# A change to a kernel

A Trainium2 kernel in raw Bass. Each change is traced through the code before it is run; then its result is given, and at the end why.

## The inputs

From the reference program:

~~~python
kernel_name = 'mk_gnn_preln_d4_gnn_r8_e872c0'
~~~

The reference program's inputs, by name, type and shape:

~~~text
x: float32 [12500, 64]
src: int32 [400000]
dst: int32 [400000]
edge_attr_32: float32 [400000, 32]
L0_gnn_W1: float32 [128, 64]
L0_gnn_b1: float32 [64]
L0_gnn_W2: float32 [64, 64]
L0_gnn_b2: float32 [64]
L1_gnn_W1_l: float32 [64, 128]
L1_gnn_b1: float32 [128]
L1_gnn_W1_r: float32 [64, 128]
L1_gnn_W2_l: float32 [128, 64]
L1_gnn_b2: float32 [64]
L1_gnn_W2_r: float32 [128, 64]
L2_gnn_W1: float32 [96, 128]
L2_gnn_b1: float32 [128]
L2_gnn_W2: float32 [128, 64]
L2_gnn_b2: float32 [64]
L2_gnn_W3: float32 [128, 128]
L2_gnn_b3: float32 [128]
L2_gnn_W4: float32 [128, 64]
L2_gnn_b4: float32 [64]
~~~

## The kernel

This version passes the check below. Parts that the changes do not touch are left out, as marked.

~~~python
import numpy as np
import concourse.bass as bass
from concourse import mybir
from contextlib import ExitStack
F32 = mybir.dt.float32
BF16 = mybir.dt.bfloat16
I32 = mybir.dt.int32
I16 = mybir.dt.int16
U8 = mybir.dt.uint8
F16 = mybir.dt.float16
ALU = mybir.AluOpType
ACT = mybir.ActivationFunctionType
AX = mybir.AxisListType.X
PART = 128
NODES, D = 12500, 64
EDGES, DE = 400000, 32
HID = 128
TILES = EDGES // PART
BLOCKS = -(-NODES // PART)
NODES_PAD = BLOCKS * PART
LAST_ROWS = NODES - (BLOCKS - 1) * PART
SLOT = 4
SLOTS = 4
UNROLL = SLOT * SLOTS
ITERS = -(-(TILES + BLOCKS - 1) // UNROLL)
STEPS = ITERS * UNROLL
SLOT_E = SLOT * PART
PAIRS_E = SLOT_E // 2
MAPPED = -(-STEPS // PART) * PART
MAP_CHUNKS = MAPPED // PART
STEP_COLS = MAPPED + UNROLL
CLERKS = 125
GRAINS = 16
PARTS_G = 15
CH = 7
CHUNKS = BLOCKS // CH
# ... lines 37 to 45 left out
GROUP = 2
SLOT_G = 8
HALF_G = SLOT_G // 2
GROUPS = (ITERS * SLOTS + SLOTS) * SLOT_G
GROUP_CHUNKS = -(-GROUPS // (2 * PART)) * 2
GROUP_COLS = 256
# ... lines 52 to 57 left out
REAL_CHUNKS = NODES_PAD // GROUP // PART
CODE = 4
NO_CODE = 500
BATCH = 4
# ... lines 62 to 64 left out
PER_CLERK = CHUNKS * PARTS_G
TILE_WORDS = 2 * PART + 1
ADJ_BLOCKS = ITERS * SLOTS * SLOT_G * GROUP // PART
HALF_B = BLOCKS // 2
CYCLE = 4 * SLOTS
EVEN = -(-TILES // SLOT)
# ... lines 71 to 90 stand in the diff
NEAR_A_WAIT = 3
MAP_COLS = 416
MAP_MMS = MAPPED // MAP_COLS
def gnn_kernel(nc, A, out):
    ctx = ExitStack()
    with ctx:
        def sb(name, shape, dt=F32, stack=ctx):
            return stack.enter_context(nc.sbuf_tensor(name, shape, dt))
# ... lines 99 to 107 left out
        def S(name):
            name = FINISHED[name][0] if name in FINISHED else OTHER_BRANCH.get(name, name)
            if name not in sems:
                sems[name] = ctx.enter_context(nc.semaphore(name))
            return sems[name]
        def earlier(name):
            return FINISHED[name][1]
        adjacency = [dram(f"adjacency{k}", (ADJ_BLOCKS, PART, COUNT_B[k] * PART), BF16) for k in range(2)]
# ... lines 116 to 130 left out
        P_WORDS = max((BLOCKS + 1) * 3 * D, BLOCKS * 3 * (D + 1)) // 2
# ... lines 132 to 139 stand in the diff
        ident = sb("ident", [PART, PART])
# ... lines 141 to 148 left out
        rows = sb("rows", [PART, SLOTS, SLOT, HID])
# ... lines 150 to 158 left out
        w_e = sb("w_e", [DE, HID])
# ... lines 160 to 175 left out
        ps = ctx.enter_context(nc.psum_tensor("ps", [PART, 8, 512], F32))
        def stage(make):
# ... lines 178 to 193 left out
        def prep_bufs(a):
# ... lines 195 to 198 left out
            return dict(ends=big[:, 0:2 * TILES].bitcast(I32).rearrange("p (k t) -> p k t", k=2), st_idx=a("st_idx", [PART, 2, MAP_CHUNKS], I16),
# ... lines 200 to 209 left out
                        node=spare[:, 0:BATCH * PART].rearrange("p (c e) -> p c e", e=PART),
                        sblk=spare[:, BATCH * PART:2 * BATCH * PART].bitcast(I32).rearrange("p (c e) -> p c e", e=PART),
                        win=xh[:, :, :, :].rearrange("p k g f -> p (k g f)").bitcast(I32).rearrange("p (c k e) -> p c k e", k=2, e=PART))
        def l0_bufs(a):
            part = PARTS_G * (PART + BLOCKS)
# ... lines 215 to 234 left out
        TURN = dict(hc=rows_w[:, 0:PART].rearrange("p (b f) -> p b f", b=2), hT=rows_w[0:D + 1, PART:3 * PART],
                    rst=rows_w[:, 3 * PART:5 * PART].rearrange("p (b f) -> p b f", b=2),
                    sums=rows_w[:, 5 * PART:6 * PART].rearrange("p (b f) -> p b f", b=2),
# ... lines 238 to 245 left out
        def l2_loop_bufs(a):
            return dict(oh=a("oh2", [PART, SLOTS, SLOT, PART]), ea=a("ea", [DE, SLOTS, SLOT, PART]),
                        act=a("act2", [PART, SLOTS, SLOT, HID]))
# ... lines 249 to 256 stand in the diff
                    gT=node_w(2 * strip_words + 8 * HID + 2, 2 * PART),
                    squares=node_w(2 * strip_words + 10 * HID + 2, 2 * D).rearrange("p (b f) -> p b f", b=2),
                    pieces=big[:, 0:(BLOCKS + 1) * HID].bitcast(BF16).rearrange("p (g w) -> p g w", w=2 * HID)[:, :, 0:3 * D])
# ... lines 260 to 271 left out
        with ExitStack() as l2_stack:
            kept = lambda name, shape, dt=F32: sb(name, shape, dt, l2_stack)
            l3_sums = kept("l3_sums", [PART, BLOCKS, D])
# ... lines 275 to 283 stand in the diff
            _, (bad,) = nc.values_load_multi_w_load_instructions(bad_row[0:1, 0:1], engines=[eng.engine], min_val=0,
                                                                 max_val=GROUPS + PART * (EVEN + HALF_B))
            return bad
# ... lines 287 to 341 stand in the diff
                         ).then_inc(S("out_stored"), 16)
# ... lines 343 to 345 left out
        def _(sp):
            sp.dma_start(MP["ends"][:, :, :], A["tile_ends"].unsqueeze(0).to_broadcast([PART, 2, TILES])).then_inc(S("ends_spread"), 16)
            sp.dma_start(MP["first"][:, :], A["grains"]).then_inc(S("grains_loaded"), 16)
            sp.dma_start(x_sb[:, 0:BLOCKS - 1, :],
                         A["x"][0:(BLOCKS - 1) * PART, :].rearrange(blocked, p=PART)).then_inc(S("x_loaded"), 16)
            sp.wait_ge(S("x_zeroed"), 1)
            sp.dma_start(x_sb[0:LAST_ROWS, BLOCKS - 1, :], A["x"][(BLOCKS - 1) * PART:, :]).then_inc(S("x_loaded"), 16)
# ... lines 353 to 459 left out
            def adjacency_blocks(layer):
                used = DENSE[layer] * 2 * BLOCKS
                def half(b, k, first):
# ... lines 463 to 469 left out
                if layer == "l1b":
                    sp.wait_ge(S("piece"), 4 * 2 * CHUNKS)
                    sp.dma_start(edges, A["edges_T"].rearrange("k p t -> p k t")).then_inc(S("ends_spread"), 16)
# ... lines 473 to 475 left out
            def attributes(i, s):
# ... lines 477 to 479 left out
                if not isinstance(i, int) or i:
                    sp.wait_ge(S("l2_pre"), i * SLOTS + (s + 1 - SLOTS))
                for k in range(SLOT):
                    sp.dma_start(L2E["ea"][:, s, k, :], A["edge_attr_T"][bass.ds(tiles[k], 1), :, :]
# ... lines 484 to 533 stand in the diff
                with sp.Fori(0, CHUNKS) as c:
# ... lines 535 to 652 left out
        def _(act):
# ... lines 654 to 768 left out
                    nc.scalar.dma_start(L2E["ea"][:, s, k, :], A["edge_attr_T"][bass.ds(tiles[k], 1), :, :]
                                        .rearrange("o f e -> (o f) e")).then_inc(S(f"l2_ea{s}"), 16)
# ... lines 771 to 785 left out
            with act.If(bad == 0):
# ... lines 787 to 814 left out
                def slot(c, j):
                    if not isinstance(c, int) or c * CYCLE + j < EVEN:
                        relu2(c * CYCLE + j, j % SLOTS, c * (CYCLE // SLOTS) + j // SLOTS)
                def node(p, j):
                    if j == 2:
                        act.wait_ge(S("l2_mT"), p + 2)
                        act.wait_ge(S("l2_g"), p + 1)
                        nc.scalar.copy(NODE["mT"], ps[:, 6, 0:2 * PART])
                        nc.scalar.copy(NODE["hT"], ps[0:D + 1, 6, 2 * PART:]).then_inc(S("l2_mT_out"), 1)
                    if j == 4:
                        act.wait_ge(S("l2_g"), p + 2)
                        act.wait_ge(S("l2_out"), p + 1)
                        nc.scalar.activation(NODE["gT"], ps[:, 7, 0:2 * PART], ACT.Relu, bias=b3_col[:, :]).then_inc(S("l2_gT"), 1)
                    if j == 8:
# ... lines 829 to 837 stand in the diff
                                        x_sb[:, bass.ds(i * 2, 2), :]).then_inc(S("out_stored"), 16)
                act.wait_ge(S("l3_x"), HALF_B)
                nc.scalar.dma_start(out[(BLOCKS - 2) * PART:(BLOCKS - 1) * PART, :], x_sb[:, BLOCKS - 2, :]).then_inc(S("out_stored"), 16)
                nc.scalar.dma_start(out[(BLOCKS - 1) * PART:, :], x_sb[0:LAST_ROWS, BLOCKS - 1, :]).then_inc(S("out_stored"), 16)
                act.wait_ge(S("out_stored"), 16 * (HALF_B + 1))
# ... lines 843 to 898 left out
        def _(dve):
            chain = [0, 0]
            def link(ins):
                chain[0] += 1
                ins.then_inc(S("dve_chain"), 1)
                dve.wait_ge(S("dve_chain"), chain[0])
# ... lines 905 to 937 left out
            junk = h_sb[:, :, :].rearrange("p g f -> p (g f)")
            link(vec.tensor_scalar(junk[:, 0:TILES], MP["ends"][:, 0, :], MP["cols"][:, 1:2], 0.0, ALU.is_lt, ALU.add,
                                   accum_out=MP["cols"][:, 2:3]))
            link(vec.tensor_scalar(junk[:, TILES:2 * TILES], MP["ends"][:, 1, :], MP["cols"][:, 0:1], 0.0, ALU.is_lt, ALU.add,
# ... lines 942 to 953 stand in the diff
            for k, shift in enumerate((-1.0, -1.0 - PART, PART - 1.0)):
# ... lines 955 to 957 left out
            vec.tensor_tensor(MP["cols"][:, 6:7], MP["cols"][:, 3:4], MP["cols"][:, 5:6], ALU.subtract).then_inc(S("block_cols"), 1)
# ... lines 959 to 1004 left out
                link(vec.tensor_tensor_scan(MP["before"][:, 1:], MP["ones"][:, 0:BLOCKS], ps[:, 6, 0:BLOCKS], 0.0, ALU.mult, ALU.add))
# ... lines 1006 to 1036 left out
            def one_hot(out_ap, source, i, s):
                for k in range(SLOT):
                    ins = vec.tensor_scalar(out_ap[:, k, :], iota_f[:, :], source[:, bass.ds(i * UNROLL + s * SLOT + k, 1)],
                                            None, ALU.is_equal)
                return ins
# ... lines 1042 to 1185 left out
            link(vec.tensor_scalar(GRP["slot"][:, :], GRP["last_i"][:, :], PART.bit_length() - 1, None, ALU.logical_shift_right))
            link(vec.scalar_tensor_tensor(GRP["in_tile"][:, :], GRP["slot"][:, :], -float(PART), last, ALU.mult, ALU.add))
            link(vec.tensor_tensor(last, GRP["slot"][:, :], step_of[:, :], ALU.subtract))
# ... lines 1189 to 1193 left out
            link(vec.tensor_scalar(GRP["slot"][:, :], GRP["last_i"][:, :], 2, None, ALU.logical_shift_right))
            link(vec.scalar_tensor_tensor(last, last, 2.0, second, ALU.mult, ALU.add))
            link(vec.scalar_tensor_tensor(last, GRP["slot"][:, :], float(2 * SLOT * PART - 2 * SLOT), last, ALU.mult, ALU.add))
# ... lines 1197 to 1307 left out
                    vec.tensor_reduce(PAIR["sums"][:, b, :], ps[:, b, 0:3 * (D + 1)].rearrange("p (k f) -> p f k", k=3), AX, ALU.add
                                      ).then_inc(S("adj_summed"), 1)
# ... lines 1310 to 1330 left out
                    vec.tensor_reduce(TURN["sums"][:, b, :], ps[:, b, 0:3 * D].rearrange("p (k f) -> p f k", k=3), AX, ALU.add
                                      ).then_inc(S("adj_summed"), 1)
                dve.wait_ge(S("adj_summed"), i * 2 + (DENSE["l1b"] * BLOCKS + 2))
                vec.tensor_tensor(TURN["sums"], TURN["sums"], broadcast(deg_inv[:, pair], [PART, 2, D]), ALU.mult).then_inc(S("l2_pair"), 1)
                vec.tensor_tensor(x, x, h_sb[:, pair, :], ALU.add).then_inc(S("l2_pair"), 1)
                dve.wait_ge(S("l2_pair"), i * 9 + 2)
                vec.tensor_tensor(x, x, TURN["sums"], ALU.add).then_inc(S("l2_pair"), 1)
# ... lines 1338 to 1357 left out
            def join2(n, s, i):
                dve.wait_ge(S(f"l2_rows{s}"), i * (16 * SLOT) + 16 * SLOT)
                dve.wait_ge(S("l2_pre"), n + 1)
                flat = lambda t: t.rearrange("p k f -> p (k f)")
                vec.tensor_tensor(flat(L2E["act"][:, s, :, :]), ps[:, s % 2, :], flat(rows[:, s, :, :]), ALU.add
                                  ).then_inc(S("l2_joined"), 1)
# ... lines 1364 to 1397 left out
            with dve.If(bad == 0):
# ... lines 1399 to 1425 left out
                update_pair(1)
# ... lines 1427 to 1433 stand in the diff
                link(vec.memset(rel_st[:, TILES:EVEN_COLS + SLOT * SLOTS], -1.0))
                update_pair(2)
                link(vec.memset(big[:, 0:ACC_WORDS], 0.0))
                with dve.Fori(3, HALF_B) as i:
                    update_pair(i)
                dve.sem_inc(S("r_ready"), 1)
# ... lines 1440 to 1484 stand in the diff
                    reduced(w, k)
# ... lines 1486 to 1496 stand in the diff
                    wide = [PART, 2, D]
# ... lines 1498 to 1500 left out
                    if j == 0:
# ... lines 1502 to 1504 left out
                        vec.tensor_copy(NODE["hi"][:, :, D:D + 1], has_edge[:, pair].unsqueeze(2)).then_inc(S("l2_nodes"), 1)
# ... lines 1506 to 1512 left out
                    if j == 7:
# ... lines 1514 to 1516 left out
                        vec.tensor_reduce(norm[1], NODE["squares"], AX, ALU.add).then_inc(S("l3_variance"), 1)
# ... lines 1518 to 1521 left out
                    if j == 10:
                        piece = [NODE["pieces"][:, pair, k * D:(k + 1) * D] for k in range(3)]
                        then(vec.tensor_copy(piece[0], h), 9)
# ... lines 1525 to 1535 stand in the diff
                    x = x_sb[:, pair, :]
                    dve.wait_ge(S("l3_sum"), w + 1)
                    vec.tensor_tensor(x, x, L2N["sums"][:, pair, :], ALU.add).then_inc(S("l3_sum"), 1)
                    reduced(w, k % 2)
                    dve.wait_ge(S("l3_sum"), w + 2)
                    dve.wait_ge(S("l3_part"), w + 3)
# ... lines 1542 to 1552 stand in the diff
                sums1 = acc(D + 1)
# ... lines 1554 to 1572 left out
                mean, wide = broadcast(small[:, 0, :], [PART, BLOCKS, D]), [PART, BLOCKS, D]
# ... lines 1574 to 1626 left out
        def _(pe):
# ... lines 1628 to 1847 left out
            def pre2(n, s, i, loads=SLOT):
                pe.wait_ge(S(f"l2_ea{s}"), i * (16 * loads) + 16 * loads)
                if not isinstance(n, int) or n >= 2:
                    pe.wait_ge(S("l2_joined"), n - 1)
                for k in range(SLOT):
                    ins = mm(ps[:, s % 2, k * HID:(k + 1) * HID], L2E["ea"][:, s, k, :], w_e[:, :], start=True, stop=True)
                ins.then_inc(S("l2_pre"), 1)
# ... lines 1855 to 1889 left out
            with pe.If(bad == 0):
                block_sums("l1a", D + 1, (hidden_turn, hidden, hidden_out))
                block_sums("l1b", D, (source_turn, source_out))
                pe.wait_ge(S("r_staged"), HALF_B)
# ... lines 1894 to 1937 stand in the diff
                        pe.wait_ge(S("l2_mT_out"), p + 1)
                        for k in range(2):
                            nc.tensor.transpose(turned(PART, 6, k), NODE["m"][:, k, :], ident[:, :])
                        for k in range(2):
                            ins = nc.tensor.transpose(turned(D + 1, 6, 2 + k), NODE["hi"][:, k, :], ident[:, :])
                        ins.then_inc(S("l2_mT"), 1)
                    if j == 3:
                        pe.wait_ge(S("l2_mT_out"), p + 2)
                        pe.wait_ge(S("l2_x"), p + 1)
                        pe.wait_ge(S("l2_gT"), p + 1)
                        mm(ps[:, 7, 0:2 * PART], w_fold[:, :], NODE["mT"], start=True, stop=False)
                        mm(ps[:, 7, 0:2 * PART], w3_h[:, :], NODE["hT"], start=False, stop=True).then_inc(S("l2_g"), 1)
                    if j == 5:
                        pe.wait_ge(S("l2_gT"), p + 2)
                        for k in range(2):
                            ins = mm(ps[:, 7, 2 * PART + k * D:2 * PART + (k + 1) * D], NODE["gT"][:, k * PART:(k + 1) * PART], w4[:, :],
                                     start=True, stop=True)
                        ins.then_inc(S("l2_out"), 1)
                cycles(pe, slot, node, unit)
# ... lines 1957 to 1971 stand in the diff
                pe.wait_ge(S("sum_added"), STEPS)
# ... lines 1973 to 2020 left out
_INS = ["x", "dst", "L0_gnn_W1", "L0_gnn_b1", "L0_gnn_W2", "L0_gnn_b2", "L1_gnn_W1_l", "L1_gnn_b1", "L1_gnn_W1_r",
        "L1_gnn_W2_l", "L1_gnn_b2", "L1_gnn_W2_r", "L2_gnn_W1", "L2_gnn_b1", "L2_gnn_W2", "L2_gnn_b2", "L2_gnn_W3", "L2_gnn_b3",
        "L2_gnn_W4", "L2_gnn_b4"]
def kernel(**inputs):
# ... lines 2025 to 2027 left out
    arrays = {name: np.ascontiguousarray(inputs[name]) for name in _INS}
    arrays["edge_attr_T"] = np.ascontiguousarray(
        np.asarray(inputs["edge_attr_32"]).reshape(TILES, PART, DE).transpose(0, 2, 1))
    src, dst = (np.asarray(inputs[name]) for name in ("src", "dst"))
    tiles = np.concatenate([np.full(1, -1, dst.dtype), dst])
# ... lines 2033 to 2039 stand in the diff
    grains[0:EDGES // GRAINS] = dst[::GRAINS]
    arrays["grains"] = grains.reshape(CLERKS, PER_CLERK)
# ... lines 2042 to 2050 left out
~~~

## The check

Each version is built for the chip and then run in the instruction-level simulator with its race detector on. The run must end, and the outputs must be finite and agree with the reference within bounds. A version can fail by a data race, a semaphore race, a deadlock, NaN or inf, wrong values, a read of memory that it has not written, or a refusal by the build. The simulator fills memory that was never written with NaN and refuses most reads of bytes that still belong to an earlier tile.

## Change 1, to the kernel above

~~~diff
--- before.py
+++ after.py
@@ -71,20 +71,25 @@
 EVEN_COLS = -(-EVEN // SLOTS) * UNROLL
 CYCLES = EVEN // CYCLE
 LEFT = EVEN - CYCLES * CYCLE
-LAG = CYCLE // 2
-NODE_STAGES = 11
-NODE_FROM = 2
-SRC_G = 7
-SPAN = 7
-UNITS = BLOCKS // SPAN
-DENSE_FROM = 6
+PAIRS = EVEN // 2
+PAIR_COLS = EVEN_COLS // (2 * SLOT)
+PAIR_T = 2 * SLOT
+CYCLE_P = CYCLE // 2
+NODE_AT = (6, 7, 9, 9, 11, 11, 13, 13, 13, 15, 15)
+LAG = NODE_AT[0]
+SRC_G = 14
+SPAN = SRC_G // 2
+UNITS = HALF_B // SPAN
+DENSE_FROM = SPAN + 1
 LOOPED = (CYCLES - DENSE_FROM) // SPAN
-SPAN_BLOCKS = 2 * SRC_G
-STRIPS = 7
-FIRST_B = (0, 4 * SPAN_BLOCKS)
-COUNT_B = (4 * SPAN_BLOCKS, BLOCKS - 4 * SPAN_BLOCKS)
-TAIL_UNITS = BLOCKS - UNITS
-TAIL_STATIC = TAIL_UNITS - 6 * STRIPS
+MORE = CYCLES - DENSE_FROM - LOOPED * SPAN
+FIRST_B = (0, 4 * SRC_G)
+COUNT_B = (4 * SRC_G, BLOCKS - 4 * SRC_G)
+TAIL_FIRST = LOOPED * HALF_B + (MORE + 1) * UNITS
+TAIL_LEFT = HALF_B - (MORE + 1) * UNITS
+TAIL_UNITS = TAIL_LEFT + HALF_B
+STRIPS = 4
+TAIL_STATIC = 2 * STRIPS
 DONE_TILE = SLOT * (CYCLE + LAG - 2)
 NEAR_EARLY = 34
 NEAR_LOOPED = BLOCKS - NEAR_EARLY
@@ -132,8 +137,8 @@
         big = sb("big", [PART, ACC_WORDS + P_WORDS])
         src_st = sb("src_st", [PART, STEP_COLS], I16)
         rel_st = sb("rel_st", [PART, STEP_COLS], I16)
-        block_row = sb("block_row", [1, STEP_COLS], I16)
-        tile_row = sb("tile_row", [PART, STEP_COLS], I16)
+        maps = sb("maps", [PART, 2 * STEP_COLS], I16)
+        block_row, tile_row = maps[0:1, 0:STEP_COLS], maps[:, STEP_COLS:]
         last_row = sb("last_row", [PART, BLOCKS], I32)
         iota_hot = sb("iota_hot", [PART, HOT], F16)
         bad_row = sb("bad_row", [1, 4], I32)
@@ -249,8 +254,8 @@
         def l2_part_bufs(a):
             return dict(part=a("l3_part", [PART, 2, 2, D]), norm=a("node_norm", [PART, 4, 2]), spare=a("node_spare", [PART, 2, D]))
         node_w = lambda at, words: big[:, (BLOCKS + 1) * HID + at:(BLOCKS + 1) * HID + at + words]
-        strip_words = 2 * SRC_G * PART // 2
-        NODE = dict(strip=node_w(0, 2 * strip_words).bitcast(BF16).rearrange("p (b o h j) -> p b o h j", b=2, o=2, j=PART),
+        strip_words = SRC_G * PART // 2
+        NODE = dict(strip=node_w(0, 2 * strip_words).bitcast(BF16).rearrange("p (o h j) -> p o h j", o=2, j=PART),
                     m=node_w(2 * strip_words, 2 * HID).rearrange("p (b f) -> p b f", b=2),
                     hi=node_w(2 * strip_words + 2 * HID, 2 * (D + 1)).rearrange("p (b f) -> p b f", b=2),
                     mT=node_w(2 * strip_words + 4 * HID + 2, 2 * PART), hT=node_w(2 * strip_words + 6 * HID + 2, 2 * PART)[0:D + 1, :],
@@ -275,9 +280,12 @@
             tail_strips = stage(lambda a: a("tail_strips", [PART, STRIPS - 2, 2, SRC_G, PART], BF16))
             L2E, L2N = l2_loop_bufs(kept), l2_part_bufs(kept)
         L2N["sums"] = l3_sums
-        strips = [tail_strips[:, k, :, :, :] for k in range(STRIPS - 2)] + [NODE["strip"][:, k, :, :, :] for k in range(2)]
+        strips = [NODE["strip"], maps[:, 0:2 * SRC_G * PART].bitcast(BF16).rearrange("p (o h j) -> p o h j", o=2, j=PART)
+                  ] + [tail_strips[:, k, :, :, :] for k in range(STRIPS - 2)]
         edges = big[:, 0:2 * EVEN_COLS].bitcast(I32).rearrange("p (k t) -> p k t", k=2)
-        masks = tile_row[:, 0:4 * EVEN_COLS // SLOT].bitcast(F32).rearrange("p (k n) -> p k n", k=2)
+        masks_at = 2 * SRC_G * PART
+        masks = maps[:, masks_at:masks_at + 4 * PAIR_COLS].bitcast(F32).rearrange("p (k n) -> p k n", k=2)
+        pair_block = maps[0:1, masks_at + 4 * PAIR_COLS:masks_at + 5 * PAIR_COLS]
         L3 = dict(sums=rows[:, 0, 0, :].rearrange("p (b f) -> p b f", b=2))
         def bad_groups(eng):
             eng.wait_ge(S("bad_known"), 1)
@@ -287,55 +295,41 @@
         block = ctx.enter_context(nc.Block())
         NORMS = ("l0", "l2")
         DENSE = {"l1a": 0, "l1b": 1, "l3": 2}
-        def node_at(node, c, j):
-            if j >= LAG:
-                node(c - 1, j - LAG)
-            elif j < NODE_STAGES - LAG:
-                node(c - 2, j + LAG)
-        def cycles(eng, slot, node, unit, spans=((0, LOOPED),)):
+        def nodes_at(node, p, j):
+            for stage, at in enumerate(NODE_AT):
+                if at == j:
+                    node(p, stage)
+        def cycles(eng, slot, node, unit, spans=((0, LOOPED),), after=lambda c, j: None):
+            def step(c, j, dense=None):
+                slot(c, j)
+                if dense:
+                    unit(dense[0], dense[1], j, dense[2])
+                after(c, j)
+                nodes_at(node, c - 1, j)
             for j in range(CYCLE):
-                slot(1, j)
-                if j >= LAG:
-                    node(0, j - LAG)
-            with eng.Fori(NODE_FROM, DENSE_FROM) as c:
+                step(1, j)
+            with eng.Fori(2, DENSE_FROM) as c:
                 for j in range(CYCLE):
-                    slot(c, j)
-                    node_at(node, c, j)
+                    step(c, j)
             for first, last in spans:
                 with eng.Fori(first, last) as g:
-                    with eng.Fori(0, SPAN // 2) as i:
+                    with eng.Fori(0, SPAN) as i:
                         for j in range(CYCLE):
-                            slot(g * SPAN + i + DENSE_FROM, j)
-                            unit(g, i, j, 0, first)
-                            node_at(node, g * SPAN + i + DENSE_FROM, j)
-                    for j in range(CYCLE):
-                        slot(g * SPAN + (SPAN // 2 + DENSE_FROM), j)
-                        unit(g, SPAN // 2, j, 1, first)
-                        node_at(node, g * SPAN + (SPAN // 2 + DENSE_FROM), j)
-                    with eng.Fori(SPAN // 2 + 1, SPAN) as i:
-                        for j in range(CYCLE):
-                            slot(g * SPAN + i + DENSE_FROM, j)
-                            unit(g, i, j, 2, first)
-                            node_at(node, g * SPAN + i + DENSE_FROM, j)
+                            step(g * SPAN + i + DENSE_FROM, j, (g, i, first))
+            with eng.Fori(0, MORE) as i:
+                for j in range(CYCLE):
+                    step(i + (LOOPED * SPAN + DENSE_FROM), j, (LOOPED, i, LOOPED))
             for j in range(CYCLE):
-                slot(CYCLES, j)
-                unit(LOOPED, 0, j, 0, LOOPED)
-                node_at(node, CYCLES, j)
-        def unit_of(g, i, n, part):
-            w = g * BLOCKS + i * UNITS + n
-            if part == 0 or (part == 1 and n < UNITS // 2):
-                return w, g * 2, i * UNITS + n
-            return w, g * 2 + 1, i * UNITS + (n - BLOCKS // 2)
+                step(CYCLES, j, (LOOPED, MORE, LOOPED))
+        def unit_of(g, i, u):
+            return g * HALF_B + i * UNITS + u, i * UNITS + u
         def tail_unit(t):
-            w, v = t + (LOOPED * BLOCKS + UNITS), t + UNITS
-            if isinstance(t, int) and v < BLOCKS // 2:
-                return w, LOOPED * 2, v
-            return w, LOOPED * 2 + 1, t + (UNITS - BLOCKS // 2)
-        def tail_node(node, t):
-            if t < NODE_STAGES - LAG:
-                node(HALF_B - 2, t + LAG)
-            elif t < 2 * NODE_STAGES - LAG:
-                node(HALF_B - 1, t - (NODE_STAGES - LAG))
+            if isinstance(t, int) and t < TAIL_LEFT:
+                return t + TAIL_FIRST, LOOPED, t + (HALF_B - TAIL_LEFT)
+            return t + TAIL_FIRST, LOOPED + 1, t - TAIL_LEFT
+        def tail_nodes(node, t):
+            for j in range(2 * t, 2 * t + 2):
+                nodes_at(node, HALF_B - 1, j + NODE_AT[0])
         def finish(sp):
             sp.wait_ge(S("result"), 1)
             sp.dma_start(out[0:(BLOCKS - 1) * PART, :].rearrange(blocked, p=PART), x_sb[:, 0:BLOCKS - 1, :]
@@ -484,50 +478,49 @@
                                  .rearrange("o f e -> (o f) e")).then_inc(S(f"l2_ea{s}"), 16)
             bad = bad_groups(sp)
             with sp.If(bad == 0):
-                sp.dma_start(masks[:, 0, :].bitcast(I32), A["slot_first"].unsqueeze(0).to_broadcast([PART, EVEN_COLS // SLOT])
+                sp.dma_start(masks[:, 0, :].bitcast(I32), A["pair_first"].unsqueeze(0).to_broadcast([PART, PAIR_COLS])
                              ).then_inc(S("ends_spread"), 16)
                 adjacency_blocks("l1a")
                 adjacency_blocks("l1b")
                 sp.wait_ge(S("r_ready"), 3)
-                def even_attributes(n, s):
-                    if not isinstance(n, int) or n >= SLOTS:
-                        sp.wait_ge(S("l2_pre"), n + (1 - SLOTS))
-                    count = SLOT if not isinstance(n, int) else min(SLOT, TILES - n * SLOT)
-                    sp.dma_start(L2E["ea"][:, s, 0:count, :], A["edge_attr_T"][bass.ds(n * SLOT, count), :, :].rearrange("t f e -> f t e")
-                                 ).then_inc(S(f"l2_ea{s}"), 16)
-                for n in range(SLOTS):
-                    even_attributes(n, n)
-                with sp.Fori(1, CYCLE // SLOTS) as i:
-                    for s in range(SLOTS):
-                        even_attributes(i * SLOTS + s, s)
+                def pair_attributes(q, b, i):
+                    if not isinstance(q, int) or q >= 2:
+                        sp.wait_ge(S("l2_pre"), q * 2 - 2)
+                    count = PAIR_T if not isinstance(q, int) else min(PAIR_T, TILES - q * PAIR_T)
+                    sp.dma_start(L2E["ea"][:, 2 * b:2 * b + 2, :, :].rearrange("f s t e -> f (s t) e")[:, 0:count, :],
+                                 A["edge_attr_T"][bass.ds(q * PAIR_T, count), :, :].rearrange("t f e -> f t e")
+                                 ).then_inc(S(f"l2_ea{b}"), 16)
+                for q in range(CYCLE_P):
+                    pair_attributes(q, q % 2, q // 2)
                 def slot(c, j):
-                    if not isinstance(c, int) or c * CYCLE + j < EVEN:
-                        even_attributes(c * CYCLE + j, j % SLOTS)
-                def strip(g, i, j, part, first):
-                    n, half = j - 2, int(first * SPAN_BLOCKS >= FIRST_B[1])
-                    if 0 <= n < UNITS:
-                        w, group, v = unit_of(g, i, n, part)
-                        sp.wait_ge(S("l3_unit"), w + 1)
-                        load_strip(NODE["strip"][:, n % 2, :, :, :], half, group, v).then_inc(S(f"l3_strip{n % 2}"), 16)
-                def load_strip(strip, half, group, v):
+                    if j % 2 == 0 and (not isinstance(c, int) or c * CYCLE_P + j // 2 < PAIRS):
+                        pair_attributes(c * CYCLE_P + j // 2, j // 2 % 2, c * (CYCLE_P // 2) + j // 4)
+                def load_strip(strip, group, v, half):
                     return sp.dma_start(strip.rearrange("p o h j -> p o (h j)"),
-                                        adjacency[half][bass.ds(v * 2, 2), :, bass.ds((group - FIRST_B[half] // SRC_G) * (SRC_G * PART), SRC_G * PART)]
+                                        adjacency[half][bass.ds(v * 2, 2), :, bass.ds(group * (SRC_G * PART) - FIRST_B[half] * PART, SRC_G * PART)]
                                         .rearrange("o p f -> p o f"))
-                edge = FIRST_B[1] // SPAN_BLOCKS
+                def strip(g, i, j, first):
+                    u = j // 2 - 1
+                    if j % 2 == 0 and 0 <= u < UNITS:
+                        w, v = unit_of(g, i, u)
+                        sp.wait_ge(S("l3_unit"), w + (2 if u == 0 else 0 if u == 1 else 1))
+                        load_strip(strips[u % 2], g, v, int(first * SRC_G >= FIRST_B[1])).then_inc(S(f"l3_strip{u % 2}"), 16)
+                edge = FIRST_B[1] // SRC_G
                 cycles(sp, slot, lambda p, j: None, strip, ((0, edge), (edge, LOOPED)))
-                sp.wait_ge(S("l2_added"), 2 * EVEN)
                 def last_strip(t, k):
                     w, group, v = tail_unit(t)
                     if not isinstance(t, int) or t >= STRIPS:
                         sp.wait_ge(S("l3_unit"), w + (3 - STRIPS))
-                    elif t >= STRIPS - 2:
-                        sp.wait_ge(S("l3_unit"), LOOPED * BLOCKS + UNITS + (t - STRIPS) + 3)
-                    load_strip(strips[k], 1, group, v).then_inc(S(f"l3_last{k}"), 16)
+                    elif t < 2:
+                        sp.wait_ge(S("l3_unit"), w + 2 - 2 * t)
+                    else:
+                        sp.wait_ge(S("l2_added"), 2 * PAIRS)
+                    load_strip(strips[k], group, v, 1).then_inc(S(f"l3_last{k}"), 16)
                 for t in range(TAIL_STATIC):
                     last_strip(t, t % STRIPS)
-                with sp.Fori(0, (TAIL_UNITS - TAIL_STATIC) // (2 * STRIPS)) as i:
-                    for k in range(2 * STRIPS):
-                        last_strip(i * (2 * STRIPS) + (TAIL_STATIC + k), k % STRIPS)
+                with sp.Fori(0, (TAIL_UNITS - TAIL_STATIC) // STRIPS) as i:
+                    for k in range(STRIPS):
+                        last_strip(i * STRIPS + (TAIL_STATIC + k), k)
             with sp.Else():
                 sp.wait_ge(S("sum_nodes"), 1)
                 sp.dma_start(h1_table.rearrange(blocked, p=PART), h_sb[:, :, :]).then_inc(S("sum_table"), 16)
@@ -829,9 +822,9 @@
                         act.wait_ge(S("l3_variance"), p + 1)
                         nc.scalar.activation(L2N["norm"][:, 2, :], L2N["norm"][:, 1, :], ACT.Sqrt, bias=eps_t[:, :],
                                              scale=1.0 / D).then_inc(S("l3_deviation"), 1)
-                cycles(act, slot, node, lambda g, i, j, part, first: None)
+                cycles(act, slot, node, lambda g, i, j, first: None)
                 for t in range(TAIL_STATIC):
-                    tail_node(node, t)
+                    tail_nodes(node, t)
                 with act.Fori(0, HALF_B - 1) as i:
                     act.wait_ge(S("l3_x"), i + 1)
                     nc.scalar.dma_start(out[bass.ds(i * (2 * PART), 2 * PART), :].rearrange(blocked, p=PART),
@@ -942,12 +935,13 @@
                                    accum_out=MP["cols"][:, 3:4]))
             link(vec.tensor_tensor(MP["cols"][:, 4:5], MP["cols"][:, 2:3], MP["cols"][:, 3:4], ALU.subtract))
             vec.tensor_scalar(MP["cols"][:, 4:5], MP["cols"][:, 4:5], 0.0, None, ALU.max).then_inc(S("block_cols"), 1)
-            whole = TILES // SLOT
-            link(vec.tensor_tensor(junk[:, 0:whole], MP["ends"][:, 1, SLOT - 1:whole * SLOT:SLOT], MP["ends"][:, 0, 0:whole * SLOT:SLOT], ALU.subtract))
-            vec.tensor_tensor(junk[:, whole:EVEN], MP["ends"][:, 1, TILES - 1:TILES], MP["ends"][:, 0, TILES - 1:TILES], ALU.subtract)
+            whole = TILES // PAIR_T
+            link(vec.tensor_tensor(junk[:, 0:whole], MP["ends"][:, 1, PAIR_T - 1:whole * PAIR_T:PAIR_T],
+                                   MP["ends"][:, 0, 0:whole * PAIR_T:PAIR_T], ALU.subtract))
+            vec.tensor_tensor(junk[:, whole:PAIRS], MP["ends"][:, 1, TILES - 1:TILES], MP["ends"][:, 0, whole * PAIR_T:whole * PAIR_T + 1], ALU.subtract)
             link(vec.tensor_scalar(GRP["after"][:, :], iota_f[:, 0:HALF_B - 1], float(2 * PART), float(2 * PART), ALU.mult, ALU.add))
             link(vec.tensor_tensor(GRP["after"][:, :], MP["ends"][:, 0, DONE_TILE:TILES:SLOT * CYCLE], GRP["after"][:, :], ALU.is_lt))
-            link(vec.tensor_scalar(junk[:, EVEN:2 * EVEN], junk[:, 0:EVEN], float(PART), 0.0, ALU.is_ge, ALU.add, accum_out=GRP["wide"][:, 0:1]))
+            link(vec.tensor_scalar(junk[:, PAIRS:2 * PAIRS], junk[:, 0:PAIRS], float(PART), 0.0, ALU.is_ge, ALU.add, accum_out=GRP["wide"][:, 0:1]))
             link(vec.tensor_reduce(GRP["wide"][:, 1:2], GRP["after"][:, :], AX, ALU.add))
             link(vec.tensor_tensor(GRP["late"][:, :], GRP["wide"][:, 0:1], GRP["wide"][:, 1:2], ALU.add))
             link(vec.tensor_scalar(MP["twice"][:, :], iota_f[:, :], 2.0, None, ALU.mult))
@@ -1427,7 +1421,7 @@
                 link(vec.scalar_tensor_tensor(rel_st[:, 0:EVEN_COLS], src, -float(PART), dst, ALU.mult, ALU.add))
                 first, block = masks[:, 0, :], masks[:, 1, :]
                 link(vec.tensor_scalar(block.bitcast(I32), first.bitcast(I32), PART.bit_length() - 1, None, ALU.logical_shift_right))
-                vec.tensor_copy(block_row[0:1, 0:EVEN_COLS // SLOT], block[0:1, :].bitcast(I32))
+                vec.tensor_copy(pair_block, block[0:1, :].bitcast(I32))
                 link(vec.scalar_tensor_tensor(first, block.bitcast(I32), -float(PART), first.bitcast(I32), ALU.mult, ALU.add))
                 link(vec.tensor_scalar(block, first, iota_p[:, :], None, ALU.is_gt))
                 link(vec.tensor_scalar(first, first, iota_p[:, :], None, ALU.is_le))
@@ -1440,45 +1434,49 @@
                 dve.wait_ge(S("r_ready"), 3)
                 dve.sem_inc(S("l3_part"), 2)
                 dve.sem_inc(S("l2_x"), 1)
-                def add_even(m, s):
+                def add_pair(p, b):
                     _, (got,) = nc.values_load_multi_w_load_instructions(
-                        block_row[0:1, bass.ds(m, 1)], engines=[dve.engine], min_val=0, max_val=BLOCKS - 1,
+                        pair_block[:, bass.ds(p, 1)], engines=[dve.engine], min_val=0, max_val=BLOCKS - 1,
                         skip_runtime_bounds_check_because="a block of a destination")
-                    dve.wait_ge(S("l2_sum"), m + 1)
-                    if not isinstance(m, int) or m:
-                        dve.wait_ge(S("l2_added"), m * 2)
+                    dve.wait_ge(S("l2_sum"), p + 1)
+                    if not isinstance(p, int) or p:
+                        dve.wait_ge(S("l2_added"), p * 2)
                     for k in range(2):
                         target = acc(HID)[:, bass.ds(got + k, 1), :].rearrange("p o f -> p (o f)")
-                        vec.scalar_tensor_tensor(target, ps[:, 4 + s % 2, 0:HID], masks[:, k, bass.ds(m, 1)], target, ALU.mult, ALU.add
+                        vec.scalar_tensor_tensor(target, ps[:, 4 + b, 6 * D:6 * D + HID], masks[:, k, bass.ds(p, 1)], target, ALU.mult, ALU.add
                                                  ).then_inc(S("l2_added"), 1)
-                def gather_even(m, s, i):
-                    add_even(m, s)
-                    if isinstance(m, int) and m + SLOTS >= EVEN:
-                        return
-                    one_hot(L2E["oh"][:, s, :, :], rel_st, i + 1, s).then_inc(S("l2_oh"), 1)
-                for s in range(SLOTS):
-                    one_hot(L2E["oh"][:, s, :, :], rel_st, 0, s).then_inc(S("l2_oh"), 1)
-                for s in range(SLOTS):
-                    join2(s, s, 0)
-                dve.wait_ge(S("l2_cleared"), 1)
-                gather_even(0, 0, 0)
-                with dve.Fori(1, CYCLE // SLOTS) as i:
-                    for s in range(SLOTS):
-                        join2(i * SLOTS + s, s, i)
-                        gather_even(i * SLOTS + (s - 3), (s - 3) % SLOTS, i + (s - 3) // SLOTS)
+                def join_pair(q, c, j):
+                    if not isinstance(q, int) or q >= 2:
+                        dve.wait_ge(S("l2_sum"), q - 1)
+                    for k in range(2):
+                        n, s = q * 2 + k, (j + k) % SLOTS
+                        dve.wait_ge(S(f"l2_rows{s}"), c * (16 * CYCLE) + (j // SLOTS + 1) * (16 * SLOT))
+                        dve.wait_ge(S("l2_pre"), n + 1)
+                        vec.tensor_tensor(L2E["act"][:, s, :, :].rearrange("p k f -> p (k f)"), ps[:, s, :],
+                                          rows[:, s, :, :].rearrange("p k f -> p (k f)"), ALU.add).then_inc(S("l2_joined"), 1)
+                    for k in range(2):
+                        s = (j + k) % SLOTS
+                        ins = one_hot(L2E["oh"][:, s, :, :], rel_st, c * (CYCLE // SLOTS) + j // SLOTS, s)
+                    ins.then_inc(S("l2_oh"), 1)
                 def slot(c, j):
-                    i, s = c * (CYCLE // SLOTS) + j // SLOTS, j % SLOTS
-                    if not isinstance(c, int) or c * CYCLE + j < EVEN:
-                        join2(c * CYCLE + j, s, i)
-                    if not isinstance(c, int) or c * CYCLE + j - 3 < EVEN:
-                        gather_even(c * CYCLE + (j - 3), (s - 3) % SLOTS, i + (s - 3) // SLOTS)
+                    if j % 2 == 0 and (not isinstance(c, int) or c * CYCLE_P + j // 2 < PAIRS):
+                        join_pair(c * CYCLE_P + j // 2, c, j)
                     if isinstance(c, int) and c == 1 and j < CHUNKS:
                         ins = vec.memset(L2N["sums"][:, j * CH:(j + 1) * CH, :], 0.0)
                         if j == CHUNKS - 1:
                             ins.then_inc(S("l3_sum"), 1)
+                def added(c, j):
+                    p = c * CYCLE_P + (j // 2 - 2)
+                    if isinstance(p, int) and p == 0 and j % 2 == 0:
+                        dve.wait_ge(S("l2_cleared"), 1)
+                    if j % 2 == 0 and (not isinstance(p, int) or p >= 0):
+                        add_pair(p, (j // 2 + 1) % 2)
+                for j in range(CYCLE):
+                    slot(0, j)
+                    added(0, j)
                 def reduced(w, k):
                     dve.wait_ge(S("l3_unit"), w + 3)
-                    vec.tensor_reduce(L2N["part"][:, k, :, :], ps[:, 2 + k, 0:6 * D].rearrange("p (o k f) -> p o f k", o=2, k=3), AX, ALU.add
+                    vec.tensor_reduce(L2N["part"][:, k, :, :], ps[:, 4 + k, 0:6 * D].rearrange("p (o k f) -> p o f k", o=2, k=3), AX, ALU.add
                                       ).then_inc(S("l3_part"), 1)
                 def totalled(w, k, v):
                     dve.wait_ge(S("l3_sum"), w + 1)
@@ -1486,11 +1484,11 @@
                     total = L2N["sums"][:, bass.ds(v * 2, 2), :]
                     dve.wait_ge(S("l3_part"), w + 3)
                     vec.tensor_tensor(total, total, L2N["part"][:, k, :, :], ALU.add).then_inc(S("l3_sum"), 1)
-                def summed(g, i, j, part, first):
-                    n = j - 1
-                    if 0 <= n < UNITS:
-                        w, group, v = unit_of(g, i, n, part)
-                        totalled(w, n % 2, v)
+                def summed(g, i, j, first):
+                    u = j // 2 - 1
+                    if j % 2 == 0 and 0 <= u < UNITS:
+                        w, v = unit_of(g, i, u)
+                        totalled(w, u % 2, v)
                 def node(p, j):
                     pair = bass.ds(p * 2, 2)
                     x, h, norm = x_sb[:, pair, :], h_sb[:, pair, :], [L2N["norm"][:, k, :] for k in range(4)]
@@ -1525,11 +1523,12 @@
                         then(vec.tensor_tensor(L2N["spare"][:, :, :], h, piece[0], ALU.subtract), 10)
                         then(vec.tensor_copy(piece[1], L2N["spare"][:, :, :]), 11)
                         vec.tensor_tensor(piece[2], L2N["spare"][:, :, :], piece[1], ALU.subtract).then_inc(S("l3_pair"), 1)
-                cycles(dve, slot, node, summed)
-                slot(CYCLES + 1, 0)
+                cycles(dve, slot, node, summed, after=added)
+                added(CYCLES + 1, 0)
+                dve.wait_ge(S("l2_added"), 2 * PAIRS)
                 def last_unit(t, k):
                     w, group, v = tail_unit(t)
-                    if isinstance(t, int) and group == 2 * LOOPED:
+                    if group == LOOPED:
                         totalled(w, k % 2, v)
                         return
                     pair, done = bass.ds(v * 2, 2), v + 1
@@ -1542,11 +1541,11 @@
                     vec.tensor_tensor(x, x, L2N["part"][:, k % 2, :, :], ALU.add).then_inc(S("l3_x"), 1)
                     dve.wait_ge(S("l3_x"), done)
                 for t in range(TAIL_STATIC):
-                    tail_node(node, t)
+                    tail_nodes(node, t)
                     last_unit(t, t)
-                with dve.Fori(0, (TAIL_UNITS - TAIL_STATIC) // (2 * STRIPS)) as i:
-                    for k in range(2 * STRIPS):
-                        last_unit(i * (2 * STRIPS) + (TAIL_STATIC + k), k)
+                with dve.Fori(0, (TAIL_UNITS - TAIL_STATIC) // STRIPS) as i:
+                    for k in range(STRIPS):
+                        last_unit(i * STRIPS + (TAIL_STATIC + k), k)
             chain[0] = chain[1]
             with dve.Else():
                 sums("l1a", D + 1)
@@ -1894,44 +1893,52 @@
                 for name in ("l2_mT", "l2_g", "l2_out"):
                     pe.sem_inc(S(name), 1)
                 pe.sem_inc(S("l3_unit"), 2)
-                def sum_even(m, s):
-                    pe.wait_ge(S("l2_relu"), m + 1)
-                    pe.wait_ge(S("l2_oh"), m + 1)
-                    if not isinstance(m, int) or m >= 2:
-                        pe.wait_ge(S("l2_added"), (m - 1) * 2)
-                    for k in range(SLOT):
-                        ins = mm(ps[:, 4 + s % 2, 0:HID], L2E["oh"][:, s, k, :], L2E["act"][:, s, k, :], start=k == 0, stop=k == SLOT - 1)
+                def pre_pair(q, c, j):
+                    pe.wait_ge(S(f"l2_ea{j // 2 % 2}"), c * (8 * CYCLE_P) + (j // 4 + 1) * 16)
+                    if not isinstance(q, int) or q >= 2:
+                        pe.wait_ge(S("l2_joined"), q * 2 - 2)
+                    for s in range(j % SLOTS, j % SLOTS + 2):
+                        for k in range(SLOT):
+                            ins = mm(ps[:, s, k * HID:(k + 1) * HID], L2E["ea"][:, s, k, :], w_e[:, :], start=True, stop=True)
+                        ins.then_inc(S("l2_pre"), 1)
+                def sum_pair(p, j, b):
+                    pe.wait_ge(S("l2_relu"), p * 2 + 2)
+                    pe.wait_ge(S("l2_oh"), p + 1)
+                    if not isinstance(p, int) or p >= 2:
+                        pe.wait_ge(S("l2_added"), p * 2 - 2)
+                    for s in range(j % SLOTS, j % SLOTS + 2):
+                        for k in range(SLOT):
+                            ins = mm(ps[:, 4 + b, 6 * D:6 * D + HID], L2E["oh"][:, s, k, :], L2E["act"][:, s, k, :],
+                                     start=s == j % SLOTS and k == 0, stop=s != j % SLOTS and k == SLOT - 1)
                     ins.then_inc(S("l2_sum"), 1)
-                for n in range(2 * SLOTS):
-                    pre2(n, n % SLOTS, n // SLOTS, 1)
-                    if n >= 2:
-                        sum_even(n - 2, (n - 2) % SLOTS)
-                with pe.Fori(2, CYCLE // SLOTS) as i:
-                    for s in range(SLOTS):
-                        pre2(i * SLOTS + s, s, i, 1)
-                        sum_even(i * SLOTS + (s - 2), (s - 2) % SLOTS)
                 def slot(c, j):
-                    if not isinstance(c, int) or c * CYCLE + j < EVEN:
-                        pre2(c * CYCLE + j, j % SLOTS, c * (CYCLE // SLOTS) + j // SLOTS, 1)
-                    if not isinstance(c, int) or c * CYCLE + j - 2 < EVEN:
-                        sum_even(c * CYCLE + (j - 2), (j - 2) % SLOTS)
-                def node_unit(k, w, strip, group):
-                    pe.wait_ge(S("l3_part"), w + 1)
-                    for o in range(2):
-                        for h in range(SRC_G):
-                            ins = mm(ps[:, 2 + k, o * 3 * D:(o + 1) * 3 * D], strip[:, o, h, :],
-                                     NODE["pieces"][:, bass.ds(group * SRC_G + h, 1), :].rearrange("p o w -> p (o w)"),
-                                     start=h == 0, stop=h == SRC_G - 1)
-                    ins.then_inc(S("l3_unit"), 1)
-                def unit(g, i, j, part, first):
-                    if j < UNITS:
-                        w, group, v = unit_of(g, i, j, part)
-                        pe.wait_ge(S(f"l3_strip{j % 2}"), g * (8 * BLOCKS) + i * (8 * UNITS) + (j // 2 + 1) * 16)
-                        if part == 0 or (part == 1 and j < UNITS // 2):
-                            pe.wait_ge(S("l3_pair"), g * SPAN + (SRC_G + 1) // 2)
+                    q = c * CYCLE_P + j // 2
+                    if j % 2 == 0:
+                        if not isinstance(q, int) or q >= 1:
+                            sum_pair(q - 1, (j - 2) % CYCLE, j // 2 % 2)
+                    elif not isinstance(q, int) or q + 1 < PAIRS:
+                        pre_pair(q + 1, c + (j + 1) // CYCLE, (j + 1) % CYCLE)
+                pre_pair(0, 0, 0)
+                for j in range(CYCLE):
+                    slot(0, j)
+                def unit_half(o, b, strip, group):
+                    for h in range(SRC_G):
+                        ins = mm(ps[:, 4 + b, o * 3 * D:(o + 1) * 3 * D], strip[:, o, h, :],
+                                 NODE["pieces"][:, bass.ds(group * SRC_G + h, 1), :].rearrange("p o w -> p (o w)"),
+                                 start=h == 0, stop=h == SRC_G - 1)
+                    return ins
+                def unit(g, i, j, first):
+                    u, b = j // 2, j // 2 % 2
+                    if u < UNITS:
+                        w, v = unit_of(g, i, u)
+                        if j % 2 == 0:
+                            count = 4 - b
+                            pe.wait_ge(S(f"l3_strip{b}"), g * (count * 16 * SPAN) + i * (count * 16) + (u // 2 + 1) * 16)
+                            pe.wait_ge(S("l3_pair"), g * SPAN + SPAN)
+                            pe.wait_ge(S("l3_part"), w + (2 if u == 0 else 1))
+                            unit_half(0, b, strips[b], g)
                         else:
-                            pe.wait_ge(S("l3_pair"), g * SPAN + SPAN)
-                        node_unit(j % 2, w, NODE["strip"][:, j % 2, :, :, :], group)
+                            unit_half(1, b, strips[b], g).then_inc(S("l3_unit"), 1)
                 def node(p, j):
                     if j == 1:
                         pe.wait_ge(S("l2_nodes"), p + 1)
@@ -1957,15 +1964,19 @@
                 def last_unit(t, k, count):
                     w, group, v = tail_unit(t)
                     pe.wait_ge(S(f"l3_last{k % STRIPS}"), count)
-                    node_unit(k % 2, w, strips[k % STRIPS], group)
+                    if isinstance(t, int) and t < 2:
+                        pe.wait_ge(S("l2_added"), 2 * (PAIRS - 1 + t))
+                    pe.wait_ge(S("l3_part"), w + (2 if isinstance(t, int) and t == 0 else 1))
+                    unit_half(0, k % 2, strips[k % STRIPS], group)
+                    unit_half(1, k % 2, strips[k % STRIPS], group).then_inc(S("l3_unit"), 1)
                 for t in range(TAIL_STATIC):
-                    if t == BLOCKS // 2 - UNITS:
+                    if t == TAIL_LEFT:
                         pe.wait_ge(S("l3_pair"), HALF_B)
                     last_unit(t, t, (t // STRIPS + 1) * 16)
-                    tail_node(node, t)
-                with pe.Fori(0, (TAIL_UNITS - TAIL_STATIC) // (2 * STRIPS)) as i:
-                    for k in range(2 * STRIPS):
-                        last_unit(i * (2 * STRIPS) + (TAIL_STATIC + k), k, i * 32 + (TAIL_STATIC // STRIPS + k // STRIPS + 1) * 16)
+                    tail_nodes(node, t)
+                with pe.Fori(0, (TAIL_UNITS - TAIL_STATIC) // STRIPS) as i:
+                    for k in range(STRIPS):
+                        last_unit(i * STRIPS + (TAIL_STATIC + k), k, i * 16 + (TAIL_STATIC // STRIPS + 1) * 16)
             with pe.Else():
                 pe.wait_ge(S("sum_nodes"), 1)
                 sums("l1a", D + 1)
@@ -2033,7 +2044,7 @@
     spread = np.zeros((2, EVEN_COLS * PART), dst.dtype)
     spread[0, 0:EDGES], spread[1, 0:EDGES] = src, dst
     arrays["edges_T"] = np.ascontiguousarray(spread.reshape(2, EVEN_COLS, PART).transpose(0, 2, 1))
-    arrays["slot_first"] = np.ascontiguousarray(spread[1, ::SLOT_E])
+    arrays["pair_first"] = np.ascontiguousarray(spread[1, ::2 * SLOT_E])
     arrays["tile_ends"] = np.ascontiguousarray(dst.reshape(TILES, PART)[:, [0, PART - 1]].T)
     arrays["tile_table"] = np.concatenate([src.reshape(TILES, PART), tiles[:-1].reshape(TILES, PART)[:, 0:1], dst.reshape(TILES, PART)], axis=1)
     grains = np.full(CLERKS * PER_CLERK, NOWHERE, dst.dtype)
~~~

### Trace

1. Hunks in order.
- Constants: pairs of slots, NODE_AT, SRC_G 7→14, STRIPS 7→4, tail counts.
- `block_row` and `tile_row` become views of one `maps`.
- NODE["strip"] becomes one 14-block strip; `strips[1]`, `masks` and `pair_block` move into `maps`.
- `cycles`, `nodes_at`, `unit_of` and the tail helpers are rewritten.
- SP: one edge DMA per pair on l2_ea0/1, and new strip waits.
- ACT: tail node calls.
- DVE: width test per pair, `join_pair`, `add_pair`, reductions from banks 4/5.
- PE: `pre_pair` in banks 0-3, `sum_pair` in columns 384-511 of banks 4/5, units in columns 0-383 of the same banks.
- Host: `pair_first`.

2. Numbers. TILES 3125, BLOCKS 98, HALF_B 49, EVEN 782, EVEN_COLS 3136, PAIRS 391, PAIR_COLS 392, CYCLES 48, LAG 6, SPAN 7, UNITS 7, DENSE_FROM 8, LOOPED 5, MORE 5. TAIL_FIRST = 245+42 = 287, TAIL_LEFT 7, TAIL_UNITS 56, TAIL_STATIC 8. 287+56 = 343 = 7 groups × 49, and (56-8)/4 = 12 is whole. FIRST_B/COUNT_B keep (0,56)/(56,42), and the edge is group 4.

3. Space. MAPPED is 3328 and STEP_COLS 3344, so `maps` has 6688 columns. Strip 1 takes 0..3584, masks 3584..5152 (784 fp32, aligned), pair_block 5152..5544. It fits. The masks and pair_block fall in tile_row columns 240..2200, inside the old masks range 0..3136, whose earlier users were already finished. Strip 1 is first loaded in cycle 8, long after the map phase. NODE's strip is 1792 words = 3584 bf16 = 2·14·128, with neighbours unmoved. tail_strips shrinks from 17920 to 14336 bytes.

4. Edge attributes. Pair q waits `q * 2 - 2` on l2_pre, which is pair q-2 finished, the previous owner of that half. PE waits `c * (8 * CYCLE_P) + (j // 4 + 1) * 16`: four DMAs per cycle per semaphore, 64 per cycle, correct. At j=15 the arguments are (c+1, 0), also correct. The last q is 390: count min(8, 5) = 5, leaving old finite data whose one-hot is zero through the -1 memset.

5. PE/DVE start. pre(0); j=1 pre(1); j=2 sum(0) into bank 5; j=3 pre(2), needing l2_joined 2. DVE joins 0 and 1, then join 2 needs l2_sum 1 and l2_pre 6, both issued by PE j=3. `added(0,4)` takes p=0 and b=(2+1)%2=1, bank 5, matching. sum(2) at j=6 needs l2_added 2, supplied there. l2_rows for c, j is 256c + 64(j//4+1), the old i·64+64. No cycle of waits appears.

6. Do sums and units in one bank break accumulation? At even j PE runs sum_pair, eight matmuls, to its stop; then half 0 of the unit; half 1 follows at odd j. All go to bank 4+(j//2)%2, one group after another, and the next even j uses the other bank. A start clears bits, not data, as the Trainium skill's PSUM page states, so finished columns survive.

7. Can DVE read bank 4+b while PE writes the unit there? DVE at j=2u+2 executes `summed`, waiting l3_unit w+3, before `added`, so both reads follow half 1. PE next writes that bank at j=2u+4, where sum_pair waits for pair 8c+u-1 to be added. DVE issues that add after `totalled` has waited l3_part w+3, so the reduction is complete too. For u=0 the previous unit in bank 4 is u=6, w-1; `w + 2` on l3_part covers it. With u=7 absent, the add at the next j=0 reads bank 5 while PE writes bank 4. The bank conflict is excluded.

8. Strips. u=0 waits w+2 (w-1 consumed), u=1 waits w (w-3 consumed), others w+1 (w-2). The initial 2 matches. Strip semaphores gain 4 or 3 DMAs per cycle, `count = 4 - b`, including i=MORE. Each load waits for its predecessor's use, so no two share a semaphore in flight.

9. Pieces. Group g needs 7g+7 pairs. Pair 7g+6 finishes at j=15 of cycle 7g+7, and group g starts in cycle 7g+8. PE there first needs the adds and joins of DVE j=14, already issued. Inside the node pipeline, DVE stage 6 at 13 needs PE stage 5 at 11, which needs ACT 4 at 11 and PE 3 at 9. DVE 9 at 15 needs ACT 8 at 13, whose relu needs the join at j=12. All run forward.

10. Early node reads. Stage 0 of pair c-1 runs at j=6, just after pair 8c+1 is added. DONE_TILE = 80 = pair 10, and the slice has 48 entries = HALF_B-1. The margin is 16 tiles, 2048 edges, against a deviation near 316 if destinations are uniform. Is the last add visible to stage 0? Lines 1502-1504 are left out. If no wait sits there, pair 8c+1 begins about 8 tiles past the boundary, so it touches later blocks, while pair 8c was waited for by `p * 2`. A hidden wait with an old slot-based count could hang; none is printed.

11. Pair width: whole=390, both slices have 390 entries, and the last uses tiles 3120 and 3124. A spread below 128 keeps each pair within blocks got and got+1. Host `::1024` gives 392 entries.

12. Tail. PE sum(390) is at (48,14), bank 5; pair 389 is in bank 4. `added(49,0)` gives p=390, b=1. PE t=0 in bank 4 waits l2_added 780 and l3_part 289; t=1 in bank 5 waits 782. SP t=0 waits 289 (w=286 used), t=1 288 (w=285 used), t=2,3 wait 782 before overlaying the loop buffers, and later ones wait w-1. PE counts are 16, 32, then 16i+48. tail_nodes covers j 6..21, so stage 10 runs at t=4, before `l3_pair` 49 at t=7. DVE t=3 needs PE t=2, whose unit needs only the reduction of t=0. The DVE branch `group == LOOPED` works with symbolic t.

13. Banks 2 and 3 are now written by pre_pair from the start. Earlier readers there belong to left-out code; PE's waits on r_staged precede them. Nothing printed contradicts the order.

14. Weighing: every printed count closes. The riskiest new access is the unit write sharing a bank with the pair sum, closed by `reduced` waiting l3_unit w+3 before `add_pair`, and by `l2_added` 2p-2. The residual risk is unseen waits on l2_added and early users of banks 2/3. The expected result is a pass.

Verdict before the run: it passes the check (chance of passing: 73 in 100).

### Result

The version passed the check. It also gave the right result on a Trainium2 chip.

## Why change 1 passed

A near version deadlocked:

~~~text
DeadlockException: Deadlock detected!
simulate(): machine quiescent with 38 timeline(s) still parked — deadlock:
  Core 0: DVE waits for an instruction of its own.
  The program has branches, so an instruction said to be still to come may never run.
  Core 0: DVE is stuck at I-9551 (RegisterAlu, just before kernel.py:1473): sum_added (Sem254) is 0
~~~

From that version to this one:

~~~diff
--- before.py
+++ after.py
@@ -1462,6 +1462,12 @@
                     if j % 2 == 0 and (not isinstance(c, int) or c * CYCLE_P + j // 2 < PAIRS):
                         join_pair(c * CYCLE_P + j // 2, c, j)
+                    if isinstance(c, int) and c == 1 and j < CHUNKS:
+                        ins = vec.memset(L2N["sums"][:, j * CH:(j + 1) * CH, :], 0.0)
+                        if j == CHUNKS - 1:
+                            ins.then_inc(S("l3_sum"), 1)
                 def added(c, j):
                     p = c * CYCLE_P + (j // 2 - 2)
+                    if isinstance(p, int) and p == 0 and j % 2 == 0:
+                        dve.wait_ge(S("l2_cleared"), 1)
                     if j % 2 == 0 and (not isinstance(p, int) or p >= 0):
                         add_pair(p, (j // 2 + 1) % 2)
~~~

The accumulators of the dense units need a seed, and the semaphore that guards them needs a first increment. In static cycle 1, `slot` clears `L2N["sums"]` in 14 pieces. The piece at j=13 (`if j == CHUNKS - 1:`) posts `ins.then_inc(S("l3_sum"), 1)`. The first `totalled`, in cycle 8 at j=2 with w=0, waits for `l3_sum` at 1. Each unit then adds one, so unit w finds w+1.

The near version lacked those lines. The only other printed `l3_sum` increments come after that wait in DVE's own stream, so DVE waited on itself. This fits the message: "DVE waits for an instruction of its own", value 0. The message names `sum_added`. `S` maps names through `OTHER_BRANCH`, whose table is not printed, so `l3_sum` likely shares that semaphore. The place agrees: counted from the hunk header, line 1473 of the near version is the `vec.tensor_reduce` in `reduced`, which `totalled` calls right after its wait for `l3_sum`.

The near version also lacked `dve.wait_ge(S("l2_cleared"), 1)` before pair 0 is added. Its run does not show what that wait prevents (not run alone).

The new sharing of banks 4 and 5 holds by code order. `totalled` waits for `l3_unit` at w+3 and precedes `added`, and `sum_pair` waits for `l2_added` at 2p-2 before PE writes that bank again.

The trace in hindsight. Steps 7, 8 and 12 carried the forecast: their bank order, strip waits and tail counts recount correctly, for example 245+42 = 287 and 287+56 = 343 = 7·49. The trace never examined the `l3_sum` seed or the moved `l2_cleared` wait, which are the lines the near version lacked, so its reasons are incomplete. Step 10 left open the unprinted waits at the node's first stage, and step 13 the early readers of banks 2 and 3; both rested on left-out lines. The pass shows no hang or reported race there in the checked run. Step 10's margin still depends on the destinations.

To carry over. When a software pipeline's prologue and slot body are rewritten, list each one-time seed and wait they held, such as the clearing memset with its first increment and the wait for cleared accumulators, and find each again before its first user on that engine.
